# Deferring the wait on the softmax normaliser (`rz`) from `weight_sums` to `finish` in the VectorE attention loop

A Trainium2 kernel in raw Bass, reviewed for correctness before it was run.

## The reference

~~~python
import numpy as np
import jax
import jax.numpy as jnp
def _softmax(x, axis=-1):
    return jax.nn.softmax(x, axis=axis)
def _gelu(x):
    return jax.nn.gelu(x, approximate=True)
def _silu(x):
    return jax.nn.silu(x)
def _sigmoid(x):
    return jax.nn.sigmoid(x)
def _layernorm(x, axis=-1, eps=1e-05):
    m = jnp.mean(x, axis=axis, keepdims=True)
    v = jnp.var(x, axis=axis, keepdims=True)
    return (x - m) / jnp.sqrt(v + eps)
def _scatter_add(tgt, idx, src, axis=0):
    return tgt.at[idx].add(src)
def _segment_sum(src, seg, n):
    return jax.ops.segment_sum(src, seg, n)
kernel_name = 'mk_gnn_preln_d2_gnn_r8_b230d1'
def setup_inputs(seed: int=0):
    np.random.seed(seed)
    _w = jnp.asarray
    def _rec_inputs():
        import jax
        import jax.numpy as jnp
        _gk = jax.random.key(seed)
        x = 7.22e-05 + 1 * jax.random.normal(jax.random.fold_in(_gk, 1), (6250, 256), jnp.float32)
        src = jax.random.randint(jax.random.fold_in(_gk, 2), (100000,), 0, 6250, jnp.int32)
        dst = jax.random.randint(jax.random.fold_in(_gk, 3), (100000,), 0, 6250, jnp.int32)
        _o = jnp.argsort(dst, stable=True)
        src = src[_o]
        dst = dst[_o]
        edge_type_64 = jax.random.randint(jax.random.fold_in(_gk, 12), (100000,), 0, 64, jnp.int32)
        return (x, src, dst, edge_type_64)
    x, src, dst, edge_type_64 = _rec_inputs()
    def _L0_gnn_setup():
        import jax, jax.numpy as jnp
        import numpy as np
        import math
        N = 4096
        E = N * 16
        D = 256
        H = 8
        DH = 32
        TD = H * DH
        FFN = 1024
        L = 2
        EPS = 1e-05
        def _layernorm(x, g, b):
            mu = jnp.mean(x, axis=-1, keepdims=True)
            var = jnp.mean(jnp.square(x - mu), axis=-1, keepdims=True)
            return (x - mu) * jax.lax.rsqrt(var + EPS) * g + b
        key = jax.random.key(seed)
        ks = jax.random.split(key, 16)
        w = lambda k, *s: jax.random.normal(k, s, dtype=jnp.float32) * 0.02
        return {'x': jax.random.normal(ks[0], (N, D), dtype=jnp.float32), 'edge_index': jax.random.randint(ks[1], (2, E), 0, N, dtype=jnp.int64).astype(jnp.int32), 'w_in': w(ks[2], D, D), 'b_in': jnp.zeros((D,), jnp.float32), 'ln1_g': jnp.ones((L, D), jnp.float32), 'ln1_b': jnp.zeros((L, D), jnp.float32), 'ln2_g': jnp.ones((L, D), jnp.float32), 'ln2_b': jnp.zeros((L, D), jnp.float32), 'wq': w(ks[3], L, D, TD), 'bq': jnp.zeros((L, TD), jnp.float32), 'wk': w(ks[4], L, D, TD), 'bk': jnp.zeros((L, TD), jnp.float32), 'wv': w(ks[5], L, D, TD), 'bv': jnp.zeros((L, TD), jnp.float32), 'wo': w(ks[6], L, TD, D), 'bo': jnp.zeros((L, D), jnp.float32), 'w1': w(ks[7], L, D, FFN), 'b1': jnp.zeros((L, FFN), jnp.float32), 'w2': w(ks[8], L, FFN, D), 'b2': jnp.zeros((L, D), jnp.float32)}
    _L0_gnn_all = _L0_gnn_setup()
    _L0_gnn_in = {k: v for k, v in _L0_gnn_all.items() if k in ('w_in', 'b_in', 'ln1_g', 'ln1_b', 'ln2_g', 'ln2_b', 'wq', 'bq', 'wk', 'bk', 'wv', 'bv', 'wo', 'bo', 'w1', 'b1', 'w2', 'b2')}
    del _L0_gnn_all
    def _L1_gnn_setup():
        import jax, jax.numpy as jnp
        import numpy as np
        N_NODES = 6250
        N_EDGES = 62500
        IN_DIM = 256
        HID = 64
        HEADS = 4
        N_REL = 64
        key = jax.random.key(seed)
        ks = jax.random.split(key, 16)
        s = 0.02
        return {'node_features': jax.random.normal(ks[0], (N_NODES, IN_DIM), jnp.float32), 'edge_index': jax.random.randint(ks[1], (2, N_EDGES), 0, N_NODES, jnp.int32), 'edge_relations': jax.random.randint(ks[2], (N_EDGES,), 0, N_REL, jnp.int32), 'query_emb': jax.random.normal(ks[3], (IN_DIM,), jnp.float32), 'Wq': jax.random.normal(ks[4], (IN_DIM, HID * HEADS), jnp.float32) * s, 'bq': jnp.zeros((HID * HEADS,), jnp.float32), 'Wk': jax.random.normal(ks[5], (IN_DIM, HID * HEADS), jnp.float32) * s, 'bk': jnp.zeros((HID * HEADS,), jnp.float32), 'Wv': jax.random.normal(ks[6], (IN_DIM, HID * HEADS), jnp.float32) * s, 'bv': jnp.zeros((HID * HEADS,), jnp.float32), 'rel_w': jax.random.normal(ks[7], (N_REL, HID), jnp.float32) * s, 'Wo': jax.random.normal(ks[8], (HID * HEADS, IN_DIM), jnp.float32) * s, 'bo': jnp.zeros((IN_DIM,), jnp.float32), 'gamma': jnp.ones((IN_DIM,), jnp.float32), 'beta': jnp.zeros((IN_DIM,), jnp.float32)}
    _L1_gnn_all = _L1_gnn_setup()
    _L1_gnn_in = {k: v for k, v in _L1_gnn_all.items() if k in ('query_emb', 'Wq', 'bq', 'Wk', 'bk', 'Wv', 'bv', 'rel_w', 'Wo', 'bo', 'gamma', 'beta')}
    del _L1_gnn_all
    return {'x': x, 'src': src, 'dst': dst, 'edge_type_64': edge_type_64, 'L0_gnn_w_in': _L0_gnn_in['w_in'], 'L0_gnn_b_in': _L0_gnn_in['b_in'], 'L0_gnn_ln1_g': _L0_gnn_in['ln1_g'], 'L0_gnn_ln1_b': _L0_gnn_in['ln1_b'], 'L0_gnn_ln2_g': _L0_gnn_in['ln2_g'], 'L0_gnn_ln2_b': _L0_gnn_in['ln2_b'], 'L0_gnn_wq': _L0_gnn_in['wq'], 'L0_gnn_bq': _L0_gnn_in['bq'], 'L0_gnn_wk': _L0_gnn_in['wk'], 'L0_gnn_bk': _L0_gnn_in['bk'], 'L0_gnn_wv': _L0_gnn_in['wv'], 'L0_gnn_bv': _L0_gnn_in['bv'], 'L0_gnn_wo': _L0_gnn_in['wo'], 'L0_gnn_bo': _L0_gnn_in['bo'], 'L0_gnn_w1': _L0_gnn_in['w1'], 'L0_gnn_b1': _L0_gnn_in['b1'], 'L0_gnn_w2': _L0_gnn_in['w2'], 'L0_gnn_b2': _L0_gnn_in['b2'], 'L1_gnn_query_emb': _L1_gnn_in['query_emb'], 'L1_gnn_Wq': _L1_gnn_in['Wq'], 'L1_gnn_bq': _L1_gnn_in['bq'], 'L1_gnn_Wk': _L1_gnn_in['Wk'], 'L1_gnn_bk': _L1_gnn_in['bk'], 'L1_gnn_Wv': _L1_gnn_in['Wv'], 'L1_gnn_bv': _L1_gnn_in['bv'], 'L1_gnn_rel_w': _L1_gnn_in['rel_w'], 'L1_gnn_Wo': _L1_gnn_in['Wo'], 'L1_gnn_bo': _L1_gnn_in['bo'], 'L1_gnn_gamma': _L1_gnn_in['gamma'], 'L1_gnn_beta': _L1_gnn_in['beta']}
def reference(x, src, dst, edge_type_64, L0_gnn_w_in, L0_gnn_b_in, L0_gnn_ln1_g, L0_gnn_ln1_b, L0_gnn_ln2_g, L0_gnn_ln2_b, L0_gnn_wq, L0_gnn_bq, L0_gnn_wk, L0_gnn_bk, L0_gnn_wv, L0_gnn_bv, L0_gnn_wo, L0_gnn_bo, L0_gnn_w1, L0_gnn_b1, L0_gnn_w2, L0_gnn_b2, L1_gnn_query_emb, L1_gnn_Wq, L1_gnn_bq, L1_gnn_Wk, L1_gnn_bk, L1_gnn_Wv, L1_gnn_bv, L1_gnn_rel_w, L1_gnn_Wo, L1_gnn_bo, L1_gnn_gamma, L1_gnn_beta):
    import jax
    import jax.numpy as jnp
    def _L0_gnn_ref(x, edge_index, w_in, b_in, ln1_g, ln1_b, ln2_g, ln2_b, wq, bq, wk, bk, wv, bv, wo, bo, w1, b1, w2, b2):
        import jax, jax.numpy as jnp
        import numpy as np
        import math
        N = 4096
        E = N * 16
        D = 256
        H = 8
        DH = 32
        TD = H * DH
        FFN = 1024
        L = 2
        EPS = 1e-05
        def _layernorm(x, g, b):
            mu = jnp.mean(x, axis=-1, keepdims=True)
            var = jnp.mean(jnp.square(x - mu), axis=-1, keepdims=True)
            return (x - mu) * jax.lax.rsqrt(var + EPS) * g + b
        n = x.shape[0]
        src0, dst0 = (edge_index[0], edge_index[1])
        deg = jax.ops.segment_sum(jnp.ones_like(src0, jnp.float32), dst0, num_segments=n)
        ar = jnp.arange(n, dtype=src0.dtype)
        src = jnp.concatenate([src0, ar])
        dst = jnp.concatenate([dst0, ar])
        h = x @ w_in + b_in
        scale = 1.0 / math.sqrt(DH)
        for l in range(L):
            xn = _layernorm(h, ln1_g[l], ln1_b[l])
            q = (xn @ wq[l] + bq[l]).reshape(n, H, DH)
            k = (xn @ wk[l] + bk[l]).reshape(n, H, DH)
            v = (xn @ wv[l] + bv[l]).reshape(n, H, DH)
            scores = jnp.einsum('ehd,ehd->eh', q[dst], k[src]) * scale
            m = jax.ops.segment_max(scores, dst, num_segments=n)
            ex = jnp.exp(scores - m[dst])
            z = jax.ops.segment_sum(ex, dst, num_segments=n)
            attn = ex / z[dst]
            agg = jax.ops.segment_sum(attn[:, :, None] * v[src], dst, num_segments=n)
            agg = jnp.where((deg > 0)[:, None, None], agg, 0.0)
            h = h + agg.reshape(n, TD) @ wo[l] + bo[l] * jnp.where(deg > 0, 1.0, 1.0)[:, None] * 0 + agg.reshape(n, TD) @ wo[l] * 0
            h = h - agg.reshape(n, TD) @ wo[l]
            h = h + (agg.reshape(n, TD) @ wo[l] + bo[l]) - bo[l] * 0
            xn2 = _layernorm(h, ln2_g[l], ln2_b[l])
            ffn = jax.nn.gelu(xn2 @ w1[l] + b1[l], approximate=False) @ w2[l] + b2[l]
            h = h + ffn
        return h
    def _L1_gnn_ref(node_features, edge_index, edge_relations, query_emb, Wq, bq, Wk, bk, Wv, bv, rel_w, Wo, bo, gamma, beta):
        import jax, jax.numpy as jnp
        import numpy as np
        N_NODES = 6250
        N_EDGES = 62500
        IN_DIM = 256
        HID = 64
        HEADS = 4
        N_REL = 64
        N = node_features.shape[0]
        D = rel_w.shape[1]
        H = Wq.shape[1] // D
        enh = node_features + 0.1 * query_emb[None, :]
        Q = (enh @ Wq + bq).reshape(N, H, D)
        K = (enh @ Wk + bk).reshape(N, H, D)
        V = (enh @ Wv + bv).reshape(N, H, D)
        src, dst = (edge_index[0], edge_index[1])
        rel = rel_w[edge_relations]
        mod_k = K[src] + 0.2 * rel[:, None, :]
        scores = jnp.einsum('ehd,ehd->eh', Q[dst], mod_k) / D ** 0.5
        seg_max = jax.ops.segment_max(scores, dst, num_segments=N)
        ex = jnp.exp(scores - seg_max[dst])
        denom = jax.ops.segment_sum(ex, dst, num_segments=N)
        w = ex / denom[dst]
        agg = jax.ops.segment_sum(w[:, :, None] * V[src], dst, num_segments=N)
        deg = jax.ops.segment_sum(jnp.ones((src.shape[0],), jnp.float32), dst, num_segments=N)
        msgs = jnp.where(deg[:, None, None] > 0, agg, V)
        out = msgs.reshape(N, H * D) @ Wo + bo
        x = out + node_features
        mu = jnp.mean(x, axis=-1, keepdims=True)
        var = jnp.var(x, axis=-1, keepdims=True)
        return (x - mu) / jnp.sqrt(var + 1e-05) * gamma + beta
    edge_index = jnp.stack([src, dst])
    h = jnp.maximum(_layernorm(x, axis=-1), 0.0)
    x = x + _L0_gnn_ref(h, edge_index, L0_gnn_w_in, L0_gnn_b_in, L0_gnn_ln1_g, L0_gnn_ln1_b, L0_gnn_ln2_g, L0_gnn_ln2_b, L0_gnn_wq, L0_gnn_bq, L0_gnn_wk, L0_gnn_bk, L0_gnn_wv, L0_gnn_bv, L0_gnn_wo, L0_gnn_bo, L0_gnn_w1, L0_gnn_b1, L0_gnn_w2, L0_gnn_b2)
    h = jnp.maximum(_layernorm(x, axis=-1), 0.0)
    x = x + _L1_gnn_ref(h, edge_index, edge_type_64, L1_gnn_query_emb, L1_gnn_Wq, L1_gnn_bq, L1_gnn_Wk, L1_gnn_bk, L1_gnn_Wv, L1_gnn_bv, L1_gnn_rel_w, L1_gnn_Wo, L1_gnn_bo, L1_gnn_gamma, L1_gnn_beta)
    return x
_drawn_inputs = setup_inputs
def setup_inputs(seed=0):
    import zlib
    import numpy as np
    out = dict(_drawn_inputs(seed))
    spreads = {'L0_gnn_b_in': (0.0, 0.1),
     'L0_gnn_ln1_g': (1.0, 0.6),
     'L0_gnn_ln1_b': (0.0, 0.484),
     'L0_gnn_ln2_g': (1.0, 0.2),
     'L0_gnn_ln2_b': (0.0, 0.424),
     'L0_gnn_bq': (0.0, 0.8),
     'L0_gnn_bk': (0.0, 2.0),
     'L0_gnn_bv': (0.0, 0.1),
     'L0_gnn_bo': (0.0, 0.1),
     'L0_gnn_b1': (0.0, 0.1),
     'L0_gnn_b2': (0.0, 0.1),
     'L1_gnn_bq': (0.0, 2.0),
     'L1_gnn_bk': (0.0, 2.0),
     'L1_gnn_bv': (0.0, 0.295),
     'L1_gnn_bo': (0.0, 0.1),
     'L1_gnn_gamma': (1.0, 0.2),
     'L1_gnn_beta': (0.0, 0.1)}
    factors = {'L0_gnn_wq': 8.0,
     'L0_gnn_wk': 8.0,
     'L1_gnn_query_emb': 7.698,
     'L1_gnn_Wq': 8.0,
     'L1_gnn_Wk': 8.0,
     'L1_gnn_rel_w': 200.0}
    for name, (base, spread) in spreads.items():
        noise = np.random.default_rng([zlib.crc32(name.encode()), seed]).standard_normal(out[name].shape)
        drawn = base * np.exp(spread * noise) if base else spread * noise
        out[name] = jnp.asarray(drawn.astype(out[name].dtype))
    for name, factor in factors.items():
        out[name] = (out[name] * factor).astype(out[name].dtype)
    return out
~~~

## The kernel before

This version passed the check below.

Parts that the change does not touch are left out, as marked.

~~~python
from contextlib import ExitStack, nullcontext
import numpy as np
import concourse.bass as bass
from concourse import mybir
F32 = mybir.dt.float32
I32 = mybir.dt.int32
BF16 = mybir.dt.bfloat16
ALU = mybir.AluOpType
ACT = mybir.ActivationFunctionType
AX_X = mybir.AxisListType.X
P = 128
N = 6250
E = 100000
D = 256
F = 1024
NB = -(-N // P)
NPAD = NB * P
KD = D // P
KF = F // P
EP = -(-E // P)
EPAD = EP * P
CH = 4
CPS = 6
W = CH * CPS
KMAX = NB + E // W
HB = 17
NHB = EP // HB // 2
TYPES = 64
GROUPS = W * TYPES // 512
CLASSES = 64
SKIP = 8191
BIG = 3e38
EPS = 1e-5
REC = 5 * D
AT_K, AT_V, AT_Q, AT_H, AT_X = (n * D for n in range(5))
OUT_RING = 3
LANDED = 16 * CH
BESIDE = 2
META_RING = 4
assert EP == HB * NHB * 2 and NB == 49
HEADS = [8, 8, 4]
RING = 4
SETTLED = []
DEPTH = 3
SCATTER_LAG = 5
STORE_LAG = 5
def settle(eng):
    eng.sem_inc(SETTLED[0], 1)
class Steps:
    def __init__(self, eng, sem, base=0):
        self.eng, self.sem, self.base, self.n = eng, sem, base, 0
# ... lines 52 to 77 left out
def build(nc, x, src, dst, edge_type_64, w, out):
    with ExitStack() as ctx:
        def sb(name, shape, dt=F32):
            return ctx.enter_context(nc.sbuf_tensor(name, shape, dt))
        def pb(name, shape, dt=F32):
            return ctx.enter_context(nc.psum_tensor(name, shape, dt))
        def sem(name):
            return ctx.enter_context(nc.semaphore(name))
        def dram(name, shape, dt=F32):
            return nc.dram_tensor(name, shape, dt).ap()
# ... lines 88 to 98 left out
        def carve(n, dt=F32, shape=None):
            words = n if dt != BF16 else -(-n // 2)
            view = arena[:, used[0]:used[0] + words].bitcast(dt)[:, 0:n]
            used[0] += words
# ... lines 103 to 110 left out
        node_rank = sb("node_rank", [P, NB + 1, 4], I32)
        has_edge = sb("has_edge", [P, NB])
        no_edge = sb("no_edge", [P, NB])
        block_row = sb("block_row", [1, NB * 2], I32)
# ... lines 115 to 147 left out
        mrun = sb("mrun", [P, 8])
        zrun = sb("zrun", [P, 8])
        rz = sb("rz", [P, 8])
        prod = sb("prod", [P, D])
        acc = sb("acc", [P, D])
# ... lines 153 to 189 left out
        EW = EP + W
# ... lines 191 to 217 left out
        GR = 7
        GC = CLASSES * NB // GR
# ... lines 220 to 274 left out
        with nc.Block() as block:
# ... lines 276 to 350 left out
            def _(dve):
                step = Steps(dve, t_step)
                step(nc.vector.memset(rel[:], 0.0))
                dve.wait_ge(t_iota, 3)
# ... lines 355 to 396 left out
                step(nc.vector.tensor_tensor(first, first, ps_big[:, 0, 0:NB], ALU.add))
                step(nc.vector.tensor_scalar(cls, deg, float(CLASSES - 1), -1.0, ALU.min, ALU.mult))
                member_v = member.rearrange("p (c b) -> p c b", b=NB)
                nc.vector.tensor_tensor(member_v, cls.unsqueeze(1).broadcast_to([P, CLASSES, NB]),
# ... lines 401 to 410 left out
                step(nc.vector.tensor_tensor(before, before, running, ALU.add))
                step(nc.vector.tensor_tensor(before, before, member, ALU.mult))
                step(nc.vector.tensor_reduce(rank_f, before.rearrange("p (c b) -> p b c", b=NB), AX_X, ALU.add))
                nc.vector.tensor_copy(payload[:, :, 1], first)
# ... lines 415 to 420 left out
                for n in range(3):
                    step(nc.vector.tensor_copy(bias_part, bias_rest))
                    step(nc.vector.tensor_tensor(bias_rest, bias_rest, bias_part, ALU.subtract))
                    if n == 0:
                        step(nc.vector.tensor_scalar(bias_parts[:], bias_part, part_mask[:, 0:1], None, ALU.mult))
                    else:
                        step(nc.vector.scalar_tensor_tensor(out=bias_parts[:], in0=bias_part,
                                                            scalar=part_mask[:, n:n + 1], in1=bias_parts[:],
                                                            op0=ALU.mult, op1=ALU.add))
                nc.vector.memset(rec_in[:], 0.0)
                dve.wait_ge(t_nodes, 16)
                step(nc.vector.tensor_copy(deg_rank, node_rank[:, 0:NB, 2]))
                nc.vector.tensor_scalar(has_edge[:], deg_rank, 1.0, None, ALU.min)
                nc.vector.tensor_scalar(no_edge[:], deg_rank, 0.0, None, ALU.is_equal).then_inc(t_degr, 1)
                dve.wait_ge(t_degT, 1)
                b0 = bt[0:NB]
                step(nc.vector.tensor_reduce(b0[:, 0:1], ps_t[0:NB, 0, :], AX_X, ALU.max))
                def ceil_div(to, of, by):
                    step(nc.vector.tensor_scalar(b0[:, 1:2], of, (by - 1) / 2, 1.0 / by, ALU.add, ALU.mult))
                    step(nc.vector.tensor_scalar(b0[:, 1:2], b0[:, 1:2], 8388608.0, None, ALU.add))
                    step(nc.vector.tensor_scalar(b0[:, 1:2], b0[:, 1:2], 8388608.0, None, ALU.subtract))
                    step(nc.vector.tensor_scalar(to, b0[:, 1:2], 1.0, None, ALU.max))
                ceil_div(b0[:, 2:3], b0[:, 0:1], CH)
                ceil_div(b0[:, 3:4], b0[:, 2:3], CPS)
                step(nc.vector.tensor_scalar(b0[:, 4:5], b0[:, 3:4], -1.0, -float(CPS), ALU.add, ALU.mult))
                step(nc.vector.tensor_tensor(b0[:, 4:5], b0[:, 4:5], b0[:, 2:3], ALU.add))
                nc.vector.tensor_copy(bt_out[0:NB, 0:1], b0[:, 4:5])
                nc.vector.tensor_scalar(bt_out[0:NB, 1:2], b0[:, 3:4], 1.0, None, ALU.subtract).then_inc(t_bt, 1)
                step(nc.vector.tensor_scalar(rel_rest[:], rel[:], 0.2, None, ALU.mult))
                for n in range(3):
                    step(nc.vector.tensor_copy(rel_part[:, n, :], rel_rest[:]))
                    step(nc.vector.tensor_tensor(rel_rest[:], rel_rest[:], rel_part[:, n, :], ALU.subtract))
                nc.vector.tensor_scalar(query[:], query[:], 0.1, None, ALU.mult)
                nc.vector.tensor_scalar(select[:].rearrange("p (s n) -> p s n", n=TYPES),
                                        iota_f[0:W, 0:W].unsqueeze(2).broadcast_to([W, W, TYPES]), part_f[0:W], None,
                                        ALU.is_equal)
                step(nc.vector.tensor_scalar(minus_type[:], part_f[:], float(TYPES), float(TYPES), ALU.is_ge, ALU.mult))
                nc.vector.tensor_tensor(minus_type[:], minus_type[:], part_f[:], ALU.subtract)
                nc.vector.memset(sc[:], 0.0)
        class Blocks:
# ... lines 461 to 466 left out
            def next(self, b):
                def word(c, lo, hi):
                    sl = slice(2 * b + c, 2 * b + c + 1) if isinstance(b, int) else bass.ds(2 * b + c, 1)
                    return self.eng.value_load(block_row[0:1, sl], min_val=lo, max_val=hi)
                last, earlier = word(0, 1, CPS), word(1, 0, KMAX)
# ... lines 472 to 480 left out
        def one(parity):
            return slice(parity, parity + 1) if isinstance(parity, int) else bass.ds(parity, 1)
        def flat(ap):
            return ap.rearrange("p a n -> p (a n)")
# ... lines 485 to 491 left out
        def scales(step, n, done):
            step(nc.vector.reciprocal(rs[:, n, 0:1], sd[:, n:n + 1]))
            nc.vector.tensor_scalar(rs[:, n, 1:2], mv[:, n, 0:1], rs[:, n, 0:1], -1.0, ALU.mult,
                                    ALU.mult).then_inc(done, 1)
        def transposes(to, of, done):
            for c in range(KD):
# ... lines 498 to 531 left out
        with nc.Block() as block:
# ... lines 533 to 599 left out
            def _(dve):
# ... lines 601 to 614 left out
                def stats_x(b):
# ... lines 616 to 618 left out
                    settle(dve)
                    step = Steps(dve, p_stepa, b * 2)
                    stats(step, 0, part(b, 4, 5), p_vara)
                    return step
                def stats_h(b):
                    step = Steps(dve, p_stepb, b * 3)
                    dve.wait_ge(p_h, b + 1)
                    step(nc.vector.tensor_copy(part(b, 3, 4), ps_w[:, 0:D]))
                    stats(step, 1, part(b, 3, 4), p_varb)
                    return step
                def slots(b, earlier, before_b):
                    with dve.Fori(0, earlier + 1) as j:
# ... lines 631 to 646 left out
                        source = flat(window[:, one(k % 2), :])
                        chain = Steps(dve, p_round, k * 3)
                        chain(nc.vector.tensor_scalar(valid[:], iota_f[:, 0:W], flat(now[:, :, 1:2]), None, ALU.is_lt))
                        nc.vector.tensor_copy(m[:, W:2 * W], source[:, W:2 * W])
                        chain(nc.vector.scalar_tensor_tensor(out=index_f[:], in0=source[:, 0:W], scalar=-float(SKIP),
                                                             in1=valid[:], op0=ALU.add, op1=ALU.mult))
                        chain(nc.vector.tensor_scalar(m[:, 0:W], valid[:], 0.5, BIG, ALU.subtract, ALU.mult))
                        nc.vector.tensor_scalar(flat(idx[:, one(k % 2), :]), index_f[:], float(SKIP), None,
                                                ALU.add).then_inc(p_slot, 1)
# ... lines 656 to 755 left out
        between = {name: sem(name) for name in (
            "mul", "score", "relk", "to_exp", "exped", "scaled", "weighted", "summed", "acc", "agg", "round", "start",
            "norm", "residual", "second", "scale1", "scale2", "aggT", "aggTs", "w", "var1", "sd1", "var2", "sd2", "rs1", "xn1", "xT1", "xTs1", "f1", "g", "f2", "rs2", "xn2", "xT2", "xTs2", "qkv", "recq", "types", "typesT", "typesTs", "pairs", "away", "onehot", "relp", "relrow", "outx", "last",
            "used", "taken")}
        numbers = sorted(handle.num for handle in between.values())
        assert numbers[-1] - numbers[0] == len(numbers) - 1
        for l in range(3):
            H = HEADS[l]
            DH = D // H
            scale = 1.0 / float(np.sqrt(DH))
            typed = l == 2
            by_rec = 32 if l == 1 else 16
            kept = AT_K if l == 0 else AT_V
            s = dict(between, **{name: sem(f"l{l}_{name}") for name in moved_by_dma})
            if l:
# ... lines 771 to 782 left out
            def iterate(eng, iteration, peeled=DEPTH):
                whole = NB - 1 if typed else NB
                for b in range(peeled):
                    iteration(b)
# ... lines 787 to 800 left out
            with nc.Block() as block:
                @block.sync
                def _(sp):
# ... lines 804 to 806 left out
                    looked_up, scored = Passed(sp, s["to_exp"]), Passed(sp, s["scaled"])
                    released = Passed(sp, s["outx" if l else "var1"])
                    def load_slots(k):
                        with sp.If(k >= 2):
# ... lines 811 to 825 left out
                    def load_record(b):
# ... lines 827 to 837 left out
                        elif l == 1:
                            load(AT_K, AT_X, row)
                            load(AT_X, REC, rec_dram[0][one(b)].rearrange("a p n -> p (a n)")[:, AT_X:REC])
                        else:
                            load(AT_V, REC, row)
                    blocks = Blocks(sp)
# ... lines 844 to 852 left out
                def _(pool):
                    summed, recorded = Passed(pool, s["summed"]), Passed(pool, s["recq"])
                    scattered, stored = Passed(pool, s["scat"], 16), Passed(pool, s["recst"], 16)
                    def scatter(b):
                        def do(u):
                            if typed:
                                to, of = out, rec_out[:, u, 0:D]
                            else:
                                to, of = kv_dram[l + 1], rec_out[:, u, AT_K:AT_K + 2 * D]
                            pool.indirect_dma_start(
# ... lines 863 to 865 left out
                        settle(pool)
                        with pool.If(b >= 1) if not isinstance(b, int) else nullcontext():
                            scattered.wait()
                            settle(pool)
                        pick(pool, b % OUT_RING, do, range(OUT_RING))
                        if typed:
                            return
                        with pool.If(b >= 1) if not isinstance(b, int) else nullcontext():
                            stored.wait()
                            settle(pool)
# ... lines 876 to 878 left out
                        def gather(c):
                            pool.wait_ge(s["used"], k * CPS + c + 1)
                            settle(pool)
                            pool.wait_ge(s["taken"], k * CPS + c + 1)
                            settle(pool)
                            for slot in range(c * CH, (c + 1) * CH):
                                pool.indirect_dma_start(
                                    kv[:, u * W + slot, :], None, kv_dram[l],
                                    bass.IndirectOffsetOnAxis(ap=idx[:, u, slot:slot + 1], axis=0),
                                    bounds_check=N - 1, oob_is_err=False).then_inc(kv_sem[c], 16)
                        for c in range(CPS):
                            if c == 0 or isinstance(filled, int):
                                gather(c)
                                continue
                            with pool.If(filled > c):
                                gather(c)
                            pool.nop()
                    blocks = Blocks(pool)
                    with pool.Fori(0, NB) as b:
                        counts = blocks.next(b)
                        def gathers(k, _, filled):
                            pool.wait_ge(s["idx"], 16 * (k + 1))
                            settle(pool)
                            pick(pool, k % 2, lambda u: gather_round(u, k, filled))
                        earlier_rounds(pool, counts, gathers)
                        gathers(*last_round(counts))
                        with pool.If(b >= SCATTER_LAG):
                            scatter(behind(b, SCATTER_LAG))
                            pool.nop()
                    for b in range(NB - SCATTER_LAG, NB):
                        scatter(b)
                    scattered.wait()
                    settle(pool)
                    if not typed:
                        stored.wait()
                        settle(pool)
                @block.vector
                def _(dve):
                    def chunk_of(k, c, z):
                        return chunks[:, one((k % 2) * CPS + c), :, z * D:(z + 1) * D].rearrange("p a s d -> p (a s) d")
                    def scores(b, k, chunk0, filled, meanwhile=lambda: None):
                        q = flat(rec_in[:, one(b % RING), AT_Q:AT_Q + D]).unsqueeze(1).broadcast_to([P, CH, D])
                        if typed:
                            dve.wait_ge(s["relrow"], GROUPS * (k + 1))
                            settle(dve)
                        def landed(c):
                            landings[c].wait()
                            dve.sem_inc(s["taken"], 1)
                        def add_relation(c):
                            at = chunk_of(k, c, 0).rearrange("p s (h d) -> p s h d", h=H)
                            nc.vector.tensor_tensor(
                                at, at, rel_of(k, c).unsqueeze(2).broadcast_to([P, CH, H, DH]),
                                ALU.add).then_inc(s["relk"], 1)
                        def products(c):
                            if typed:
                                dve.wait_ge(s["relk"], chunk0 + c + 1)
                            at = chunk_of(k, c, 0)
                            nc.vector.tensor_tensor(at, at, q, ALU.mult).then_inc(s["mul"], 1)
                        def head_sums(c):
                            dve.wait_ge(s["mul"], chunk0 + c + 1)
                            settle(dve)
                            nc.vector.tensor_reduce(
                                scw[:, slice(c * CH * H, (c + 1) * CH * H) if isinstance(c, int) else
                                    bass.ds(c * (CH * H), CH * H)].rearrange("p (s h) -> p s h", h=H),
                                chunk_of(k, c, 0).rearrange("p s (h d) -> p s h d", h=H), AX_X,
                                ALU.add).then_inc(s["score"], 1)
                        def next_chunk(c):
                            landed(c)
                            if typed:
                                if c:
                                    products(c - 1)
                                add_relation(c)
                            else:
                                products(c)
                            if c:
                                head_sums(c - 1)
                        next_chunk(0)
                        for c in range(1, CPS):
                            if isinstance(filled, int):
                                next_chunk(c)
                            else:
                                with dve.If(filled > c):
                                    next_chunk(c)
                                    dve.nop()
                                with dve.Else():
                                    dve.sem_inc(s["taken"], 1)
                                    dve.nop()
                            if c == BESIDE:
                                meanwhile()
                                settle(dve)
                        if typed:
                            products(filled - 1)
                        head_sums(filled - 1)
                    def rel_of(k, c):
                        at = slice(c * CH * TYPES, (c + 1) * CH * TYPES) if isinstance(c, int) else bass.ds(
                            c * (CH * TYPES), CH * TYPES)
                        return rel_rows[:, one(k % 2), at].rearrange("p a (s d) -> p (a s) d", d=TYPES)
                    def maxima(step, k, chunk0, filled):
                        dve.wait_ge(s["meta"], 16 * (k + 1))
                        settle(dve)
                        dve.wait_ge(s["score"], chunk0 + filled)
                        cap = flat(meta[:, one(k % META_RING), 0:W]).unsqueeze(2).broadcast_to([P, W, H])
                        nc.vector.tensor_copy(smw[:, W * H:], mrun[:, 0:H])
                        step(nc.vector.tensor_tensor(smw[:, 0:W * H].rearrange("p (s h) -> p s h", h=H),
                                                     scw.rearrange("p (s h) -> p s h", h=H), cap, ALU.min))
                        step(nc.vector.tensor_reduce(mrun[:, 0:H], smw.rearrange("p (s h) -> p h s", h=H), AX_X,
                                                     ALU.max))
                        view = smw.rearrange("p (s h) -> p s h", h=H)
                        nc.vector.tensor_tensor(view, view, mrun[:, 0:H].unsqueeze(1).broadcast_to([P, W + 1, H]),
                                                ALU.subtract).then_inc(s["to_exp"], 1)
                    def rescale(step, b, k):
                        dve.wait_ge(s["exped"], k + 1)
                        dve.wait_ge(s["acc"], k + 1)
                        alpha = exw[:, W * H:]
                        step(nc.vector.tensor_tensor(
                            acc_scaled[:].rearrange("p (h d) -> p h d", h=H), acc[:].rearrange("p (h d) -> p h d", h=H),
                            alpha.unsqueeze(2).broadcast_to([P, H, DH]), ALU.mult))
                        step(nc.vector.tensor_tensor(alpha, alpha, zrun[:, 0:H], ALU.mult))
                        nc.vector.tensor_reduce(zrun[:, 0:H], exw.rearrange("p (s h) -> p h s", h=H), AX_X,
                                                ALU.add).then_inc(s["scaled"], 1)
                    def weigh(k, chunk0, filled):
                        with dve.Fori(0, filled) as c:
                            at = chunk_of(k, c, 1).rearrange("p s (h d) -> p s h d", h=H)
                            wt = exw[:, bass.ds(c * (CH * H), CH * H)].rearrange("p (s h) -> p s h", h=H)
                            nc.vector.tensor_tensor(at, at, wt.unsqueeze(3).broadcast_to([P, CH, H, DH]),
                                                    ALU.mult).then_inc(s["weighted"], 1)
                        dve.nop()
                    def start(b):
                        dve.wait_ge(s["rec"], by_rec * (b + 1))
                        r = rec_in[:, one(b % RING), :]
                        step = Steps(dve, s["start"], b * (1 if typed else 2))
                        if typed:
                            nc.vector.memset(mrun[:], -1e37)
                            step(nc.vector.tensor_copy(zrun[:, 0:H], no_edge[:, one(b)].broadcast_to([P, H])))
                        else:
                            nc.vector.memset(zrun[:], 1.0)
                            step(nc.vector.tensor_tensor(prod[:], flat(r[:, :, AT_Q:AT_Q + D]), flat(r[:, :, AT_K:AT_K + D]), ALU.mult))
                            step(nc.vector.tensor_reduce(mrun[:, 0:H], prod[:].rearrange("p (h d) -> p h d", h=H),
                                                         AX_X, ALU.add))
                    def weight_sums(b, k):
                        step = Steps(dve, s["norm"], b * (1 if typed else 2))
                        dve.wait_ge(s["scaled"], k + 1)
                        if typed:
                            step(nc.vector.reciprocal(rz[:, 0:H], zrun[:, 0:H]))
                        else:
                            step(nc.vector.reciprocal(rz[:, 0:H], zrun[:, 0:H]))
                            step(nc.vector.tensor_scalar(rz[:, 0:H], rz[:, 0:H], has_edge[:, one(b)], None, ALU.mult))
                    def finish(b, rounds):
                        dve.wait_ge(s["summed"], rounds)
                        nc.vector.tensor_tensor(
                            agg[:].rearrange("p (h d) -> p h d", h=H), ps_acc[:, 0:D].rearrange("p (h d) -> p h d", h=H),
                            rz[:, 0:H].unsqueeze(2).broadcast_to([P, H, DH]), ALU.mult).then_inc(s["agg"], 1)
                    def residual(b):
                        step = Steps(dve, s["residual"], b * 2)
                        dve.wait_ge(s["w"], b + 1)
                        step(nc.vector.tensor_tensor(h1[:], flat(rec_in[:, one(b % RING), AT_H:AT_H + D]),
                                                     ps_t2_w[:, D:2 * D],
                                                     ALU.add))
                        stats(step, 0, h1[:], s["var1"])
                    def second(b):
                        step = Steps(dve, s["second"], b * (1 if typed else 2))
                        x_in = flat(rec_in[:, one(b % RING), AT_X:AT_X + D])
                        to = rec_out[:, one(b % OUT_RING), :]
                        if not isinstance(b, int) or b >= OUT_RING:
                            with nullcontext() if isinstance(b, int) else dve.If(b >= OUT_RING):
                                scattered.wait()
                                settle(dve)
                                if not typed:
                                    stored.wait()
                                    settle(dve)
                                dve.nop()
                        nc.vector.tensor_copy(scatter_to[:, one(b % OUT_RING)], flat(node_rank[:, one(b), 0:1]))
                        if typed:
                            dve.wait_ge(s["xn1"], b + 1)
                            step(nc.vector.tensor_tensor(xna[:], xna[:], gamma[:], ALU.mult))
                            nc.vector.tensor_tensor(xnb[:], beta[:], x_in, ALU.add).then_inc(s["outx"], 1)
                            dve.wait_ge(s["outx"], b + 1)
                            nc.vector.tensor_tensor(flat(to[:, :, 0:D]), xna[:], xnb[:], ALU.add).then_inc(s["recq"], 1)
                            return
                        dve.wait_ge(s["f2"], b + 1)
                        if l == 0:
                            h = flat(to[:, :, AT_H:AT_H + D])
                            step(nc.vector.tensor_tensor(h, h1[:], ps_w[:, D:2 * D], ALU.add))
                            stats(step, 1, h, s["var2"])
                        else:
                            step(nc.vector.tensor_tensor(h1[:], h1[:], ps_w[:, D:2 * D], ALU.add))
                            x1 = flat(to[:, :, AT_X:AT_X + D])
                            nc.vector.tensor_tensor(x1, h1[:], x_in, ALU.add).then_inc(s["outx"], 1)
                            dve.wait_ge(s["outx"], b + 1)
                            stats(step, 1, x1, s["var2"])
                    def scales1(b):
                        dve.wait_ge(s["sd1"], b + 1)
                        scales(Steps(dve, s["scale1"], b), 0, s["rs1"])
                    def scales2(b):
                        dve.wait_ge(s["sd2"], b + 1)
                        scales(Steps(dve, s["scale2"], b), 1, s["rs2"])
                    def iteration(b):
                        def second_part():
                            if exists(b - 2):
                                second(b - 2)
                        if exists(b):
                            counts = blocks.next(b)
                            k, chunk0, filled = last_round(counts)
                            start(b)
                            def finish_last():
                                if exists(b - 1):
                                    finish(b - 1, counts[3])
                            def whole(k, chunk0, filled):
                                extra = Steps(dve, s["round"], dve.snap(extras, min_val=0))
                                scores(b, k, chunk0, filled)
                                maxima(extra, k, chunk0, filled)
                                rescale(extra, b, k)
                                weigh(k, chunk0, filled)
                                dve.reg_add(extras, extras, 4)
                            late = exists(b - 1)
                            earlier = counts[2]
                            if late:
                                settle(dve)
                                with dve.If(earlier > 0):
                                    finish_last()
                            settle(dve)
                            earlier_rounds(dve, counts, whole)
                            last = Steps(dve, s["last"], b * 4)
                            def finish_late():
                                settle(dve)
                                with dve.If(earlier == 0):
                                    finish_last()
                            scores(b, k, chunk0, filled, finish_late if late else lambda: None)
                            second_part()
                            maxima(last, k, chunk0, filled)
                        else:
                            if exists(b - 1):
                                finish(b - 1, dve.snap(blocks.rounds, min_val=1))
                            second_part()
                        if exists(b - 1):
                            residual(b - 1)
                        if exists(b):
                            rescale(last, b, k)
                        if exists(b - 2) and not typed:
                            scales2(b - 2)
                        if exists(b - 1):
                            scales1(b - 1)
                        if exists(b):
                            weight_sums(b, k)
                            weigh(k, chunk0, filled)
                    extras = dve.alloc_register(f"l{l}_extras")
                    dve.reg_mov(extras, 0)
                    landings = [Passed(dve, kv_sem[c], LANDED) for c in range(CPS)]
                    dve.sem_inc(s["taken"], CPS)
                    scattered, stored = Passed(dve, s["scat"], 16), Passed(dve, s["recst"], 16)
                    blocks = Blocks(dve)
                    iterate(dve, iteration)
                @block.scalar
                def _(act):
                    def sum_out(k):
                        act.wait_ge(s["summed"], k + 1)
                        nc.scalar.copy(acc[:], ps_acc[:, 0:D]).then_inc(s["acc"], 1)
                    def free_unused(k, filled):
                        act.wait_ge(s["summed"], k + 1)
                        settle(act)
                        with act.If(filled < CPS):
                            with act.Fori(filled, CPS):
                                act.sem_inc(s["used"], 1)
                            act.nop()
                    def turn_sums(b):
                        act.wait_ge(s["aggT"], b + 1)
                        nc.scalar.copy(aggT[:], ps_t).then_inc(s["aggTs"], 1)
                    def exp_round(k):
                        act.wait_ge(s["to_exp"], k + 1)
                        nc.scalar.activation(exw, smw, ACT.Exp, scale=scale).then_inc(s["exped"], 1)
                    def relation_rows(k):
                        act.wait_ge(s["meta"], 16 * (k + 1))
                        settle(act)
                        nc.scalar.copy(types[:], flat(meta[:, one(k % META_RING), W:2 * W])).then_inc(s["types"], 1)
                        act.wait_ge(s["typesT"], k + 1)
                        nc.scalar.copy(typesT, ps_types).then_inc(s["typesTs"], 1)
                        def away(g):
                            act.wait_ge(s["pairs"], k * GROUPS + g + 1)
                            nc.scalar.activation(onehotT[:, g, :], ps_pairs[g], ACT.Abs,
                                                 bias=minus_type[:]).then_inc(s["away"], 1)
                        def matched(g):
                            act.wait_ge(s["away"], k * GROUPS + g + 1)
                            nc.scalar.activation(onehotT[:, g, :], onehotT[:, g, :], ACT.Relu, scale=-1.0,
                                                 bias=1.0).then_inc(s["onehot"], 1)
                        away(0)
                        away(1)
                        matched(0)
                        away(2)
                        matched(1)
# ... lines 1168 to 1172 left out
                    def start(b, k):
# ... lines 1174 to 1178 left out
                        if typed:
                            nc.scalar.activation(acc[:], flat(rec_in[:, one(b % RING), AT_V:AT_V + D]), ACT.Copy,
                                                 scale=no_edge[:, one(b)]).then_inc(s["acc"], 1)
                        else:
                            nc.scalar.copy(acc[:], flat(rec_in[:, one(b % RING), AT_V:AT_V + D])).then_inc(s["acc"], 1)
                    def feed_forward(b):
# ... lines 1185 to 1198 left out
                    def normed2(b):
                        to = rec_out[:, one(b % OUT_RING), :]
                        act.wait_ge(s["rs2"], b + 1)
                        if l == 0:
                            nc.scalar.activation(xnb[:], flat(to[:, :, AT_H:AT_H + D]), ACT.Identity,
                                                 scale=rs[:, 1, 0:1], bias=rs[:, 1, 1:2]).then_inc(s["xn2"], 1)
                        else:
                            nc.scalar.activation(xnb[:], flat(to[:, :, AT_X:AT_X + D]), ACT.Relu,
                                                 scale=rs[:, 1, 0:1], bias=rs[:, 1, 1:2]).then_inc(s["xn2"], 1)
                            act.wait_ge(s["xn2"], b + 1)
                            nc.scalar.copy(flat(to[:, :, AT_H:AT_H + D]), xnb[:])
                    def turn_normed(b):
                        act.wait_ge(s["xT2"], b + 1)
                        for c in range(KD):
                            if l == 0:
                                ins = nc.scalar.activation(xnbT[:, c, :], ps_t2[:, c, :], ACT.Identity,
                                                           scale=ln1[:, 1, 0, c:c + 1], bias=ln1[:, 1, 1, c:c + 1])
                            else:
                                ins = nc.scalar.activation(xnbT[:, c, :], ps_t2[:, c, :], ACT.Identity,
                                                           bias=query[:, c:c + 1])
# ... lines 1219 to 1372 left out
_WEIGHTS = [
# ... lines 1374 to 1378 left out
def kernel(**inputs):
# ... lines 1380 to 1383 left out
    def give(name, a):
        arrays[f"in_{name}"] = a
        aps[name] = nc.dram_tensor(f"in_{name}", a.shape, mybir.dt.from_np(a.dtype), kind="ExternalInput").ap()
# ... lines 1387 to 1396 left out
    out = nc.dram_tensor("out", (N, D), F32, kind="ExternalOutput").ap()
# ... lines 1398 to 1401 left out
~~~

## The change

After each destination block's last round, VectorE inverts the softmax denominator into `rz`, and in the untyped layers masks it with `has_edge`. Only `finish` uses `rz`, one iteration later. The change therefore lets VectorE continue into `weigh` without waiting for the last normaliser instruction, and `finish` waits on `s["norm"]` just before reading `rz`. The increments per block stay at one in the typed layer and two in the others.

~~~diff
--- before.py
+++ after.py
@@ -1015,16 +1015,18 @@
                             step(nc.vector.tensor_tensor(prod[:], flat(r[:, :, AT_Q:AT_Q + D]), flat(r[:, :, AT_K:AT_K + D]), ALU.mult))
                             step(nc.vector.tensor_reduce(mrun[:, 0:H], prod[:].rearrange("p (h d) -> p h d", h=H),
                                                          AX_X, ALU.add))
                     def weight_sums(b, k):
-                        step = Steps(dve, s["norm"], b * (1 if typed else 2))
                         dve.wait_ge(s["scaled"], k + 1)
                         if typed:
-                            step(nc.vector.reciprocal(rz[:, 0:H], zrun[:, 0:H]))
+                            nc.vector.reciprocal(rz[:, 0:H], zrun[:, 0:H]).then_inc(s["norm"], 1)
                         else:
-                            step(nc.vector.reciprocal(rz[:, 0:H], zrun[:, 0:H]))
-                            step(nc.vector.tensor_scalar(rz[:, 0:H], rz[:, 0:H], has_edge[:, one(b)], None, ALU.mult))
+                            Steps(dve, s["norm"], b * 2)(nc.vector.reciprocal(rz[:, 0:H], zrun[:, 0:H]))
+                            nc.vector.tensor_scalar(rz[:, 0:H], rz[:, 0:H], has_edge[:, one(b)], None,
+                                                    ALU.mult).then_inc(s["norm"], 1)
                     def finish(b, rounds):
+                        dve.wait_ge(s["norm"], (b + 1) * (1 if typed else 2))
+                        settle(dve)
                         dve.wait_ge(s["summed"], rounds)
                         nc.vector.tensor_tensor(
                             agg[:].rearrange("p (h d) -> p h d", h=H), ps_acc[:, 0:D].rearrange("p (h d) -> p h d", h=H),
                             rz[:, 0:H].unsqueeze(2).broadcast_to([P, H, DH]), ALU.mult).then_inc(s["agg"], 1)
~~~

## The check

The check is the build for the chip, then a run in the instruction-level simulator with its race detector on. The run must end, and the outputs must be finite and agree with the reference within bounds. The ways it can end:

A. it passes
B. a data race: two accesses to the same memory (SBUF, PSUM or DRAM) that nothing orders, a PSUM bank conflict among them
C. a semaphore race: a wait that different increments can meet, or an increment or clear that is not ordered with a wait and can change what the wait sees
D. deadlock or hang: instructions wait on each other for ever, whether the build finds the cycle, the simulator stops, or the run times out
E. NaN or inf turns up in an output or on the way
F. wrong values: finite, but they differ from the reference by more than the check allows
G. a read of memory that was never written or still holds another tile's data, or an access out of bounds
H. the build refuses the kernel: no space, an operand or instruction that the hardware rules do not allow, or a check of the builder such as low-precision accumulation
I. the chip stops the program with an error

## The review, before the run

**Count of `norm`.** Typed: one increment per block, and `finish(b)` waits for `b + 1`. Untyped: two per block, and `finish(b)` waits for `2(b + 1)`. The inner `Steps` wait for `2b + 1` comes after `finish(b-1)` has seen `2b`, so only the reciprocal of block b can meet it. All increments come from VectorE in program order. For block 48 the waits are 49 and 98, and both are reached.

**Is `finish` called once per block?** The branches `dve.If(earlier > 0)` and `dve.If(earlier == 0)` are complementary, and the tail iteration calls it directly. The awaited instructions are always issued one iteration earlier, so there is no deadlock. Every `norm` increment is also consumed before the layer ends. The two adjacent waits are separated by `settle(dve)`, as elsewhere.

**`rz`, write then read.** `weight_sums(b)` writes it, and `finish(b)` reads it behind the new wait. Safe. In the untyped layers the reciprocal is still waited for before the in-place multiply by `has_edge`.

**`rz`, read then rewrite.** `finish(b)` reads it and `weight_sums(b+1)` rewrites it. In between, `residual(b)` waits on `s["w"]`, which depends on `agg` through the transposes, and `maxima` has its own steps. Safe.

**Other state the old wait covered.** `scales1` leaves its last `tensor_scalar` unwaited, and that instruction reads `mv` and `rs`. In the typed layer the next VectorE self-wait is now the `s["start"]` step in `start(b+1)`. Only instructions issued before that wait are exposed: the multiplies of `weigh`, `memset(mrun)` and the copy into `zrun`. The last reader of `mrun` is the subtraction in `maxima`. It is ordered through `to_exp`, then ScalarE, then the `exped` wait in `rescale`. Safe.

**`zrun`, the least trusted place.** In the typed layer `weight_sums(b)` now ends with `nc.vector.reciprocal(rz[:, 0:H], zrun[:, 0:H]).then_inc(s["norm"], 1)` and no wait. `weigh` follows, and it issues multiplies but waits for nothing. The next iteration's `start(b+1)` waits only on `s["rec"]`, then issues `memset(mrun)` and `tensor_copy(zrun[:, 0:H], no_edge[...])`. That overwrites the operand of the reciprocal.

- The `rec` wait does not help. The record load runs ahead in a ring of four, and its release uses `outx` of a much earlier block.
- `weighted` is incremented after the reciprocal, but VectorE does not wait on it.
- The new `norm` wait sits in `finish(b)`, which is called after `start(b+1)`, so it is too late for this write.
- With numbers: block 0's reciprocal raises `norm` to 1. `start(1)` writes `zrun` with no wait for 1, and the wait for 1 first appears in `finish(0)`.

The untyped layers escape, because their reciprocal keeps its `Steps` wait before `memset(zrun[:], 1.0)`.

**Does same-engine order suffice?** The Trainium skill (VectorE: DVE Perf Modes) says the drain between VectorE instructions does not make a same-engine read after write safe. It gives no such measurement for a write after a read, and an in-order stream would probably return the right values here. The kernel, however, waits where a write after a read is the only hazard. The first `step` in `rescale` separates a read of `alpha` from its overwrite. The third `chain` in `slots` protects only `valid` on the next trip. No visible code leaves such a pair unordered. This suggests that the detector counts program order as no ordering for either kind of pair.

**Numerics, shapes, build.** The arithmetic and access patterns are unchanged. Wait expressions such as `(b + 1) * 2` resemble existing ones. No new buffer is introduced.

Chances: A 33%, B 59%, C 2%, D 2%, E 0.5%, F 1.5%, G 0.5%, H 1%, I 0.5%.

Forecast: B.

## The result

The version failed with a data race.

~~~text
RaceCondition: Single-core race (core 0)
WRITE(zrun) without proper synchronization with prior op READ(zrun) which is DVE instruction #4865, but this WRITE is only synchronized with DVE instructions through #4864.
Prior Instruction I-13661 : DVE Reciprocal wait:S[scaled]>=R[DVE_tmp_13364] out=[dt.float32@rz_set:[[8, 128], [1, 4]]] in=[dt.float32@zrun_set:[[8, 128], [1, 4]]]  update:S[norm]++1
Current Instruction I-13719 : DVE TensorCopy out=[dt.float32@zrun_set:[[8, 128], [1, 4]]] in=[dt.float32@no_edge_set+1:[[49, 128], [0, 4]]]  update:S[start]++1
~~~

## The repair

A later version passed the same check. Against the failing version:

~~~diff
--- before.py
+++ after.py
@@ -1001,18 +1001,21 @@
                             at = chunk_of(k, c, 1).rearrange("p s (h d) -> p s h d", h=H)
                             wt = exw[:, bass.ds(c * (CH * H), CH * H)].rearrange("p (s h) -> p s h", h=H)
                             nc.vector.tensor_tensor(at, at, wt.unsqueeze(3).broadcast_to([P, CH, H, DH]),
                                                     ALU.mult).then_inc(s["weighted"], 1)
                         dve.nop()
                     def start(b):
                         dve.wait_ge(s["rec"], by_rec * (b + 1))
                         r = rec_in[:, one(b % RING), :]
                         step = Steps(dve, s["start"], b * (1 if typed else 2))
+                        if not isinstance(b, int) or b:
+                            settle(dve)
+                            dve.wait_ge(s["norm"], b * (1 if typed else 2))
                         if typed:
                             nc.vector.memset(mrun[:], -1e37)
                             step(nc.vector.tensor_copy(zrun[:, 0:H], no_edge[:, one(b)].broadcast_to([P, H])))
                         else:
                             nc.vector.memset(zrun[:], 1.0)
                             step(nc.vector.tensor_tensor(prod[:], flat(r[:, :, AT_Q:AT_Q + D]), flat(r[:, :, AT_K:AT_K + D]), ALU.mult))
                             step(nc.vector.tensor_reduce(mrun[:, 0:H], prod[:].rearrange("p (h d) -> p h d", h=H),
                                                          AX_X, ALU.add))
                     def weight_sums(b, k):
~~~

## Why

**The fault.** In the typed layer the change replaced `step(nc.vector.reciprocal(rz[:, 0:H], zrun[:, 0:H]))` with `nc.vector.reciprocal(rz[:, 0:H], zrun[:, 0:H]).then_inc(s["norm"], 1)`. The increment stayed, but the wait moved to `finish`.

For the reciprocal's own operands the old wait did two things. It ordered the write of `rz` before its use in `finish`. It also ordered the read of `zrun` before the next block overwrites it. The new wait restores only the first. (The body of `Steps` is left out; its use here shows that a step waits for its own increment.)

**Placing the message.** Four columns of `zrun` and a copy from `no_edge` mean the typed layer, where `H` is 4. The operand `no_edge_set+1` is column 1, so the write is `start(1)`, in one of the peeled trips that use integer `b`. `weight_sums(1)` comes later than `start(1)`, so the reciprocal before it is that of `weight_sums(0)`.

**Order of events.**
1. In `iteration(0)`, `rescale` increments `scaled`. The reciprocal waits for it, reads `zrun` and will raise `norm` to 1 on completion.
2. `weigh` issues its multiplies. VectorE waits for none of them before `start(1)`.
3. In `iteration(1)`, `start(1)` waits for `rec`, a record load that says nothing about the reciprocal.
4. `memset(mrun)` and then the copy into `zrun` are issued. The copy carries no wait.
5. The first wait for `norm >= 1` stands in `finish(0)`, which is called after `start(1)`.

At step 4 VectorE has therefore observed its own work only up to the instruction before the reciprocal. The message says the same: the read is #4865 and the write is ordered only "through #4864". #4864 is probably the reduction in `rescale`, though the numbering rule is not shown.

**The repair.** `dve.wait_ge(s["norm"], b * (1 if typed else 2))` in `start` is the cure. In the typed layer `norm` reaches `b` only when the reciprocal of block `b-1` has completed, so the write of `zrun` follows that read. This is real ordering and does not merely hide the report. The wait also stays behind `weigh`, so the deferral survives.

The guard `if not isinstance(b, int) or b:` skips block 0, where the wait would be for 0. The `settle(dve)` separates two adjacent waits, as elsewhere in the kernel. Whether the check needs it here is not run.

The untyped value `b * 2` is not needed for `zrun`. There the reciprocal keeps its `Steps` wait before `memset(zrun[:], 1.0)`, and the untyped branch of `start` does not write `rz`. A repair limited to the typed case is not run.

With the repair, the wait in `finish(b-1)` repeats the one in `start(b)` wherever both run. It is still the only one for the last block, which no `start` follows.

**Not settled.** The typed layer is the last of the three. That the report falls there suggests layers 0 and 1 passed this point, but the output does not say whether the checker reports the first race in program order.

## On a chip

Probably no harm: the overwrite is on the same engine, and the multiplies of `weigh` stand between it and the read. The Trainium skill (VectorE: DVE Perf Modes) reports stale data without a semaphore only for a read after a write, and says one intervening VectorE operation removed it. Nothing shown measures a write after a read between two VectorE instructions, so this rests on the code and that neighbouring measurement.

## The review in hindsight

The forecast was right, and it named the pair, the layer and the trip: "block 0's reciprocal raises `norm` to 1. `start(1)` writes `zrun` with no wait for 1". The message shows exactly that pair.

The deciding step was to ask what else the old wait had covered, and to follow the reciprocal's input `zrun` as well as its output `rz`. Placing `finish(b)` after `start(b+1)` then showed that the new wait comes too late for the overwrite.

The remaining doubt was whether the detector accepts program order on one engine for a write after a read. The review settled it from the kernel's habit of waiting where that hazard stands alone, as in the first `step` of `rescale`. That example is sound. The companion claim that the third `chain` in `slots` "protects only `valid` on the next trip", and the general statement that no visible code leaves such a pair unordered, were asserted more broadly than the shown lines allow. The result did not depend on them.

## What to carry to other kernels

When a wait is moved later, list both what the awaited instruction writes and what it reads. For everything it writes, find the next reader and the next writer, and for every operand it reads, find the next writer. Check that the new wait, or another that covers the instruction, stands before each of them. This race detector does not take program order on VectorE as ordering, even for a write after a read. In a pipelined loop, check the call order across trips: here `start(b+1)` runs before `finish(b)`.
